# A change to a kernel

A Trainium2 kernel in raw Bass. Each change is traced through the code before it is run; then its result is given, and at the end why.

## The inputs

From the reference program:

~~~python
kernel_name = 'mk_cond_resid_d1_seqx_r2_bba3f0'
_drawn_inputs = setup_inputs
def setup_inputs(seed: int=0):
    np.random.seed(seed)
    _w = jnp.asarray
    def _rec_inputs():
        import jax
        import jax.numpy as jnp
        _rk = jax.random.key(seed)
        x = -0.000125 + 0.9999 * jax.random.normal(jax.random.fold_in(_rk, 1), (16, 512, 512), jnp.float32)
        _lenS = 512 - jax.random.randint(jax.random.fold_in(_rk, 7), (16,), 0, max(1, 512 // 4) + 1, jnp.int32)
        _lenS2 = 512 - jax.random.randint(jax.random.fold_in(_rk, 8), (16,), 0, max(1, 512 // 4) + 1, jnp.int32)
        cond_1024 = -0.00493535 + 1.00056 * jax.random.normal(jax.random.fold_in(_rk, 11), (16, 512), jnp.float32)
        return (x, cond_1024)
    x, cond_1024 = _rec_inputs()
    def _L0_cond_setup():
        import jax, jax.numpy as jnp
        import numpy as np
        import math
        N, T, D, H = (64, 256, 512, 512)
        key = jax.random.key(seed)
        k1, k2, k3, k4 = jax.random.split(key, 4)
        x = jax.random.normal(k1, (N, T, D), dtype=jnp.float32)
        h0 = jax.random.normal(k2, (N, H), dtype=jnp.float32)
        Wx = jax.random.normal(k3, (D, 4 * H), dtype=jnp.float32) / math.sqrt(D)
        Wh = jax.random.normal(k4, (H, 4 * H), dtype=jnp.float32) / math.sqrt(H)
        b = jnp.zeros((4 * H,), dtype=jnp.float32)
        return {'x': x, 'h0': h0, 'Wx': Wx, 'Wh': Wh, 'b': b}
    _L0_cond_all = _L0_cond_setup()
    _L0_cond_in = {k: v for k, v in _L0_cond_all.items() if k in ('Wx', 'Wh', 'b')}
    del _L0_cond_all
    return {'x': x, 'cond_1024': cond_1024, 'L0_cond_Wx': _L0_cond_in['Wx'], 'L0_cond_Wh': _L0_cond_in['Wh'], 'L0_cond_b': _L0_cond_in['b']}
def setup_inputs(seed=0):
    import zlib
    import numpy as np
    out = dict(_drawn_inputs(seed))
    spreads = {'L0_cond_b': (0.0, 0.1)}
    factors = {}
    for name, (base, spread) in spreads.items():
        noise = np.random.default_rng([zlib.crc32(name.encode()), seed]).standard_normal(out[name].shape)
        drawn = base * np.exp(spread * noise) if base else spread * noise
        out[name] = jnp.asarray(drawn.astype(out[name].dtype))
    for name, factor in factors.items():
        out[name] = (out[name] * factor).astype(out[name].dtype)
    return out
~~~

## The kernel

This version passes the check below.

~~~python
from contextlib import ExitStack
import concourse.bass as bass
from concourse import mybir
ALU = mybir.AluOpType
ACT = mybir.ActivationFunctionType
AX = mybir.AxisListType
F32 = mybir.dt.float32
F16 = mybir.dt.float16
BF16 = mybir.dt.bfloat16
I32 = mybir.dt.int32
TINY = 2.0 ** -60
G, Q, C, B = 4, 4, 4, 16
NG = 2
CHUNK = 16
QUARTER = 4
QUARTERS = CHUNK // QUARTER
GATE_ORDER = (3, 1, 0, 2)
def lstm_kernel(nc, x, h0, wx, wh, bias, out):
    P, T = out.shape[0], out.shape[1]
    F = C * B
    CHUNKS = T // CHUNK
    HALF = CHUNK // 2
    GL = 256
    assert P == 128 and T % CHUNK == 0 and CHUNKS >= 2 and x.shape[1] == T // 2
    with ExitStack() as ctx:
        def sb(name, shape, dt):
            return ctx.enter_context(nc.sbuf_tensor(name, shape, dt))
        def psum(name, shape, dt):
            return ctx.enter_context(nc.psum_tensor(name, shape, dt))
        def sem(name):
            return ctx.enter_context(nc.semaphore(name))
        w32 = {k: sb(f"{k}32", [128, C, NG * Q, GL], F32) for k in ("wx", "wh")}
        w_high = {k: sb(f"{k}_high", [128, C, NG * Q, GL], F16) for k in ("wx", "wh")}
        w_low = {k: sb(f"{k}_low", [128, C, NG * Q, GL], F16) for k in ("wx", "wh")}
        b_rows = sb("b_rows", [128, NG, GL], F32)
        h0_feat = sb("h0_feat", [128, C, B], F32)
        ones = sb("ones", [128, 128], F32)
        ones_16 = sb("ones_16", [128, 128], BF16)
        w_tops = sb("w_tops", [128, 2, C], F32)
        tops = sb("tops", [128, 3], F32)
        bounds = sb("bounds", [128, 3], F32)
        exponents = sb("exponents", [128, 3], I32)
        scale_bits = sb("scale_bits", [128, 3], I32)
        inverse_bits = sb("inverse_bits", [128, 3], I32)
        wx_scale, wh_scale, h0_scale = (scale_bits[:, n:n + 1].bitcast(F32) for n in range(3))
        wx_inverse, wh_inverse = (inverse_bits[:, n:n + 1].bitcast(F32) for n in range(2))
        half_scale = sb("half_scale", [128, 2], F32)
        top_scale = sb("top_scale", [128, 1], F32)
        h0_cap = sb("h0_cap", [128, 1], F32)
        factors = sb("factors", [128, 4], F32)
        x_tops = sb("x_tops", [128, 4], F32)
        x_top = sb("x_top", [128, 1], BF16)
        x_bound = sb("x_bound", [128, 1], F32)
        x_exponent = sb("x_exponent", [128, 1], I32)
        x_scale_bits = sb("x_scale_bits", [128, 1], I32)
        acc_scale = sb("acc_scale", [128, 1], F32)
        scales = [sb(f"scales{i}", [128, 4], F32) for i in range(2)]
        inverses = [sb(f"inverses{i}", [128, 4], I32) for i in range(2)]
        x_ring = [sb(f"x_ring{i}", [128, CHUNK // 2, 2 * F], F32) for i in range(2)]
        x_halves = sb("x_halves", [128, CHUNK // 2, C, 2, 2 * B], F16)
        step_mask = sb("step_mask", [128, 2], F32)
        out_ring = [sb(f"out_ring{i}", [128, HALF, F], F32) for i in range(2)]
        h_halves = [sb(f"h_halves{i}", [128, C, 3, B], F16) for i in range(2)]
        h_feat = [sb(f"h_feat{i}", [128, C, B], F32) for i in range(2)]
        turned = [sb(f"turned{n}", [128, 8, 2, B], F32) for n in range(NG)]
        o_preact = [sb(f"o_preact{n}", [128, 2, B], F32) for n in range(NG)]
        gates = [[sb(f"gates{p}{n}", [128, 5, 2 * B], F32) for n in range(NG)] for p in range(2)]
        products = [sb(f"products{n}", [128, 2, 2 * B], F32) for n in range(NG)]
        o_gate = [sb(f"o_gate{n}", [128, 2 * B], F32) for n in range(NG)]
        acc = [psum(f"acc{p}", [128, NG, 512], F32) for p in range(2)]
        x_acc = [psum(f"x_acc{i}", [128, NG, GL], F32) for i in range(2)]
        wx_sums = acc[1][:, 1, 0:4]
        wh_sums = acc[0][:, 1, 0:4]
        mailbox = [psum(f"mailbox{n}", [128, 512], F32) for n in range(NG)]
        preact = [mailbox[n][:, 0:96].rearrange("p (k b) -> p k b", b=B) for n in range(NG)]
        cell = [mailbox[n][:, 128:128 + 2 * B] for n in range(NG)]
        x_sums = mailbox[1][:, 256:257]
        cell_tanh = [mailbox[n][:, 480:480 + 2 * B] for n in range(NG)]
        w_loaded = {k: [sem(f"{k}_loaded{c}") for c in range(C)] for k in ("wx", "wh")}
        b_loaded = sem("b_loaded")
        h0_loaded = sem("h0_loaded")
        x_loaded = [sem(f"x_loaded{i}") for i in range(2)]
        out_free = [sem(f"out_free{i}") for i in range(2)]
        ones_ready = sem("ones_ready")
        zeroed = sem("zeroed")
        dve_setup = sem("dve_setup")
        tops_ready = sem("tops_ready")
        sums_ready = sem("sums_ready")
        wx_scale_ready = sem("wx_scale_ready")
        wh_scale_ready = sem("wh_scale_ready")
        wx_high_done = sem("wx_high_done")
        wh_high_done = sem("wh_high_done")
        wx_low_done = sem("wx_low_done")
        wh_low_done = sem("wh_low_done")
        b_ready = sem("b_ready")
        x_tops_done = sem("x_tops_done")
        x_top_ready = sem("x_top_ready")
        x_sum_ready = sem("x_sum_ready")
        x_scale_ready = sem("x_scale_ready")
        scale_step = sem("scale_step")
        x_high_ready = sem("x_high_ready")
        x_ready = sem("x_ready")
        acc_opened = sem("acc_opened")
        bias_placed = sem("bias_placed")
        x_summed = sem("x_summed")
        acc_filled = sem("acc_filled")
        mask_cleared = sem("mask_cleared")
        mask_ready = sem("mask_ready")
        acc_ready = sem("acc_ready")
        turned_ready = sem("turned_ready")
        preact_ready = sem("preact_ready")
        gates_ready = sem("gates_ready")
        o_preact_ready = [sem(f"o_preact_ready{n}") for n in range(NG)]
        o_ready = sem("o_ready")
        products_ready = sem("products_ready")
        cell_ready = sem("cell_ready")
        cell_kept = sem("cell_kept")
        h_parts_ready = [sem(f"h_parts_ready{n}") for n in range(NG)]
        h_high_ready = sem("h_high_ready")
        h_feat_ready = sem("h_feat_ready")
        h_ready = sem("h_ready")
        out_ready = sem("out_ready")
        block = ctx.enter_context(nc.Block())
        @block.sync
        def _(sp):
            for c in range(C):
                sp.dma_start(w32["wx"][:, c, 0:Q], wx[:, c, 0:Q]).then_inc(w_loaded["wx"][c], 16)
            sp.dma_start(x_ring[0][:], x[:, 0:CHUNK // 2, :]).then_inc(x_loaded[0], 16)
            for c in range(C):
                sp.dma_start(w32["wh"][:, c, 0:Q], wh[:, c, 0:Q]).then_inc(w_loaded["wh"][c], 16)
            sp.dma_start(x_ring[1][:], x[:, CHUNK // 2:CHUNK, :]).then_inc(x_loaded[1], 16)
            for first in range(0, T, QUARTER):
                chunk, at = divmod(first, CHUNK)
                half, slot = divmod(at, HALF)
                sp.wait_ge(out_ready, first + QUARTER)
                sp.dma_start(out[:, first:first + QUARTER, :], out_ring[half][:, slot:slot + QUARTER]).then_inc(out_free[half], 16)
                if chunk + 2 < CHUNKS:
                    ahead = first // 2 + CHUNK
                    sp.dma_start(x_ring[chunk % 2][:, at // 2:at // 2 + QUARTER // 2], x[:, ahead:ahead + QUARTER // 2, :])\
                        .then_inc(x_loaded[chunk % 2], 16)
            for half in range(2):
                sp.wait_ge(out_free[half], 32 * CHUNKS + 1)
        @block.gpsimd
        def _(pool):
            pool.memset(ones[:], 1.0).then_inc(ones_ready, 1)
            pool.memset(ones_16[:], 1.0).then_inc(ones_ready, 1)
            for p in range(2):
                pool.memset(h_halves[p][:], 0.0).then_inc(zeroed, 1)
                for n in range(NG):
                    pool.memset(gates[p][n][:], 0.0).then_inc(zeroed, 1)
            for half in range(2):
                pool.memset(out_ring[half][:], 0.0).then_inc(out_free[half], 1)
            for parity in range(2):
                pool.memset(step_mask[:, parity:parity + 1], parity).then_inc(mask_cleared, 1)
            pool.wait_ge(mask_cleared, 2)
            for j in range(Q):
                for parity in range(2):
                    pool.memset(step_mask[32 * j:32 * j + B, parity:parity + 1], 1 - parity).then_inc(mask_ready, 1)
            pool.wait_ge(mask_ready, 2 * Q)
            for half in range(2):
                pool.wait_ge(out_free[half], 1)
            for t in range(T):
                pool.wait_ge(turned_ready, NG * t + 1)
                pool.tensor_tensor(o_preact[0][:], turned[0][:, 6:8, 0, :], turned[0][:, 6:8, 1, :], ALU.add)\
                    .then_inc(o_preact_ready[0], 1)
                par = t % 2
                following = (t + 1) // CHUNK % 2
                if t + 1 < T and (t + 1) % CHUNK == 0 or t == 0:
                    pool.wait_ge(x_scale_ready, (t + 1) // CHUNK + 1)
                for n in range(NG):
                    pool.wait_ge(o_ready, NG * t + n + 1)
                    pool.tensor_scalar(o_gate[n][:], gates[par][n][:, 4, :], 1.0, scales[following][:, 1:2], ALU.add, ALU.mult)\
                        .then_inc(h_parts_ready[n], 1)
        @block.scalar
        def _(act):
            for c in range(C):
                act.dma_start(w32["wx"][:, c, Q:], wx[:, c, Q:]).then_inc(w_loaded["wx"][c], 16)
            act.dma_start(h0_feat[:], h0).then_inc(h0_loaded, 16)
            for c in range(C):
                act.dma_start(w32["wh"][:, c, Q:], wh[:, c, Q:]).then_inc(w_loaded["wh"][c], 16)
            act.dma_start(b_rows[:], bias).then_inc(b_loaded, 16)
            def high_of_w(k, n, c, done):
                act.activation(w_high[k][:, c, :, 0:64], w32[k][:, c, :, 0:64], ACT.Copy, scale=scale_bits[:, n:n + 1].bitcast(F32))
                act.activation(w_high[k][:, c, :, 64:GL], w32[k][:, c, :, 64:GL], ACT.Copy, scale=half_scale[:, n:n + 1])\
                    .then_inc(done, 1)
            act.wait_ge(wx_scale_ready, 1)
            for c in range(C):
                high_of_w("wx", 0, c, wx_high_done)
            def high_of_x(chunk, q):
                two = slice(QUARTER // 2 * q, QUARTER // 2 * (q + 1))
                act.activation(x_halves[:, two, :, 0, :], x_ring[chunk % 2][:, two, :].rearrange("p t (c b) -> p t c b", b=2 * B),
                               ACT.Copy, scale=scales[chunk % 2][:, 0:1]).then_inc(x_high_ready, 1)
            rescale = [act.alloc_register(f"rescale{p}") for p in range(2)]
            b_scale = [act.alloc_register(f"b_scale{p}") for p in range(2)]
            act.wait_ge(wh_scale_ready, 1)
            high_of_w("wh", 1, 0, wh_high_done)
            act.wait_ge(x_loaded[0], 16)
            act.wait_ge(x_scale_ready, 1)
            high_of_x(0, 0)
            high_of_w("wh", 1, 1, wh_high_done)
            high_of_x(0, 1)
            high_of_w("wh", 1, 2, wh_high_done)
            high_of_w("wh", 1, 3, wh_high_done)
            act.reg_load(rescale[0], inverses[0][0:1, 3:4])
            act.reg_load(b_scale[0], scales[0][0:1, 3:4].bitcast(I32))
            def place_bias(pair):
                act.activation(x_acc[pair % 2][:], b_rows[:], ACT.Copy, scale=b_scale[2 * pair // CHUNK % 2]).then_inc(bias_placed, 1)
            def fill(t):
                act.activation(acc[t % 2][:, :, 0:GL], x_acc[t // 2 % 2][:], ACT.Copy, scale=step_mask[:, t % 2:t % 2 + 1])\
                    .then_inc(acc_filled, 1)
            act.wait_ge(b_ready, 1)
            act.wait_ge(acc_opened, 2 * NG + 2)
            place_bias(0)
            place_bias(1)
            act.wait_ge(mask_ready, 2 * Q)
            act.wait_ge(x_summed, 1)
            fill(0)
            for t in range(T):
                par = t % 2
                chunk, at = divmod(t, CHUNK)
                if t % 2 == 1 and t + 3 < T:
                    act.wait_ge(acc_filled, t + 1)
                    place_bias((t + 3) // 2)
                if t + 1 < T:
                    if t % 2 == 1:
                        act.wait_ge(x_summed, (t + 1) // 2 + 1)
                    fill(t + 1)
                def three_gates(n):
                    act.wait_ge(preact_ready, NG * t + n + 1)
                    act.activation(gates[par][n][:, 1:4, :], preact[n].rearrange("p (g c) b -> p g (c b)", c=2), ACT.Tanh,
                                   scale=rescale[chunk % 2]).then_inc(gates_ready, 1)
                def last_gate(n):
                    act.wait_ge(o_preact_ready[n], t + 1)
                    act.activation(gates[par][n][:, 4, :], o_preact[n][:].rearrange("p c b -> p (c b)"), ACT.Tanh,
                                   scale=rescale[chunk % 2]).then_inc(o_ready, 1)
                def tanh_of_cell(n):
                    act.wait_ge(cell_ready, NG * t + n + 1)
                    act.activation(cell_tanh[n], cell[n], ACT.Tanh, scale=0.5)\
                        .then_inc(h_parts_ready[n], 1)
                three_gates(0)
                last_gate(0)
                three_gates(1)
                tanh_of_cell(0)
                last_gate(1)
                tanh_of_cell(1)
                if chunk == 0 and at in (0, 1):
                    high_of_x(chunk, at + 2)
                if at in (11, 12, 13, 14) and chunk + 1 < CHUNKS:
                    if at == 11:
                        act.wait_ge(x_scale_ready, chunk + 2)
                        act.reg_load(rescale[(chunk + 1) % 2], inverses[(chunk + 1) % 2][0:1, 3:4])
                        act.reg_load(b_scale[(chunk + 1) % 2], scales[(chunk + 1) % 2][0:1, 3:4].bitcast(I32))
                        act.wait_ge(x_loaded[(chunk + 1) % 2], 16 + 16 * QUARTERS * ((chunk + 1) // 2))
                    high_of_x(chunk + 1, at - 11)
        @block.tensor
        def _(pe):
            pe.wait_ge(ones_ready, 2)
            pe.wait_ge(tops_ready, 1)
            pe.matmul(wx_sums[:, 0:1], ones[:], tops[:, 0:1], start=True, stop=True).then_inc(sums_ready, 1)
            pe.wait_ge(x_top_ready, 1)
            pe.matmul(x_sums, ones_16[:], x_top[:], start=True, stop=True).then_inc(x_sum_ready, 1)
            pe.wait_ge(tops_ready, 2)
            pe.matmul(wh_sums[:, 1:3], ones[:], tops[:, 1:3], start=True, stop=True).then_inc(sums_ready, 1)
            def input_part(pair, of):
                for c in of:
                    for half, w in ((0, w_high["wx"]), (1, w_high["wx"]), (0, w_low["wx"])):
                        for j in range(Q):
                            last = pe.matmul(x_acc[pair % 2][32 * j:32 * j + 32], x_halves[:, pair % (CHUNK // 2), c, half],
                                             w[:, c].rearrange("p (n q) g -> p q n g", q=Q)[:, j],
                                             start=False, stop=False, skip_group_check=True)
                return last
            def recurrent_low(par, n, of):
                for c in of:
                    for j in range(Q):
                        pe.matmul(acc[par][32 * j:32 * j + 32, n, 0:GL], h_halves[1 - par][:, c, 0:2], w_low["wh"][:, c, n * Q + j],
                                  start=False, stop=False, skip_group_check=True)
            def recurrent_high(par, n, of):
                for c in of:
                    for j in range(Q):
                        last = pe.matmul(acc[par][32 * j:32 * j + 32, n, 0:GL], h_halves[1 - par][:, c, 1:3], w_high["wh"][:, c, n * Q + j],
                                         start=False, stop=c == C - 1, skip_group_check=True)
                return last
            pe.wait_ge(wx_low_done, C)
            pe.wait_ge(zeroed, 6)
            for p in range(2):
                for n in range(NG):
                    for j in range(Q):
                        opened = pe.matmul(acc[p][32 * j:32 * j + 32, n, 0:GL], h_halves[0][:, 0, 0:2], w_high["wx"][:, 0, j],
                                           start=True, stop=False, skip_group_check=True)
                    opened.then_inc(acc_opened, 1)
            for i in range(2):
                for j in range(Q):
                    opened = pe.matmul(x_acc[i][32 * j:32 * j + 32], h_halves[0][:, 0, 0:2],
                                       w_high["wx"][:, 0].rearrange("p (n q) g -> p q n g", q=Q)[:, j],
                                       start=True, stop=False, skip_group_check=True)
                opened.then_inc(acc_opened, 1)
            pe.wait_ge(x_ready, 1)
            pe.wait_ge(bias_placed, 1)
            input_part(0, (0, 1, 2, 3)).then_inc(x_summed, 1)
            pe.wait_ge(bias_placed, 2)
            input_part(1, (0, 1))
            pe.wait_ge(acc_filled, 1)
            pe.wait_ge(h_ready, NG)
            for c in range(C):
                pe.wait_ge(wh_low_done, c + 1)
                recurrent_low(0, 0, (c,))
                first = recurrent_high(0, 0, (c,))
                recurrent_low(0, 1, (c,))
                second = recurrent_high(0, 1, (c,))
                if c == C - 1:
                    first.then_inc(acc_ready, 1)
                    second.then_inc(acc_ready, 1)
            for t in range(T):
                par = t % 2
                chunk, at = divmod(t, CHUNK)
                if t > 0:
                    pe.wait_ge(h_high_ready, NG * t + 1)
                    recurrent_low(par, 0, (0, 1))
                    recurrent_low(par, 1, (0, 1))
                    pe.wait_ge(h_ready, NG * t + 1)
                    recurrent_high(par, 0, (0, 1))
                    pe.wait_ge(h_high_ready, NG * t + 2)
                    recurrent_low(par, 0, (2, 3))
                    pe.wait_ge(h_ready, NG * t + 2)
                    recurrent_high(par, 0, (2, 3)).then_inc(acc_ready, 1)
                    recurrent_high(par, 1, (0, 1))
                    recurrent_low(par, 1, (2, 3))
                    recurrent_high(par, 1, (2, 3)).then_inc(acc_ready, 1)
                if at == 6 and chunk + 1 < CHUNKS:
                    pe.wait_ge(x_top_ready, chunk + 2)
                    pe.matmul(x_sums, ones_16[:], x_top[:], start=True, stop=True).then_inc(x_sum_ready, 1)
                if t + 1 < T:
                    pair = (t + 3) // 2
                    if 2 * pair >= T:
                        pe.wait_ge(acc_filled, t + 2)
                    elif t % 2 == 1:
                        if at == 13:
                            pe.wait_ge(x_ready, QUARTERS * (chunk + 1) + 1)
                        pe.wait_ge(bias_placed, pair + 1)
                        input_part(pair, (0,))
                        pe.wait_ge(acc_filled, t + 2)
                        input_part(pair, (1,))
                    else:
                        input_part(pair, (2,))
                        pe.wait_ge(acc_filled, t + 2)
                        input_part(pair, (3,)).then_inc(x_summed, 1)
        @block.vector
        def _(dve):
            count = [0]
            def then(ins):
                count[0] += 1
                ins.then_inc(dve_setup, 1)
                dve.wait_ge(dve_setup, count[0])
            def search_w(k, n, c):
                dve.wait_ge(w_loaded[k][c], 32)
                dve.tensor_reduce(w_tops[:, n, c:c + 1], w32[k][:, c], AX.XY, ALU.max, apply_absolute_value=True)\
                    .then_inc(dve_setup, 1)
                count[0] += 1
            def scale_of(sums, a, b):
                then(dve.tensor_scalar(bounds[:, a:b], sums[:, a:b], TINY, None, ALU.max))
                then(dve.tensor_scalar(exponents[:, a:b], bounds[:, a:b].bitcast(I32), 0x7F800000, None, ALU.bitwise_and))
                dve.tensor_scalar(scale_bits[:, a:b], exponents[:, a:b], -1.0, float((127 + 14 + 127) << 23), ALU.mult, ALU.add)
                then(dve.tensor_scalar(inverse_bits[:, a:b], exponents[:, a:b], float(-(14 << 23)), None, ALU.add))
            def low_of_w(k, n, c, high_done, done):
                dve.wait_ge(high_done, c + 1)
                dve.scalar_tensor_tensor(w_low[k][:, c, :, 0:64], w32[k][:, c, :, 0:64], scale_bits[:, n:n + 1].bitcast(F32),
                                         w_high[k][:, c, :, 0:64], ALU.mult, ALU.subtract)
                dve.scalar_tensor_tensor(w_low[k][:, c, :, 64:GL], w32[k][:, c, :, 64:GL], half_scale[:, n:n + 1],
                                         w_high[k][:, c, :, 64:GL], ALU.mult, ALU.subtract).then_inc(done, 1)
            for c in range(C):
                search_w("wx", 0, c)
            dve.wait_ge(dve_setup, count[0])
            dve.tensor_reduce(tops[:, 0:1], w_tops[:, 0], AX.X, ALU.max).then_inc(tops_ready, 1)
            dve.wait_ge(x_loaded[0], 16)
            dve.tensor_reduce(x_top[:], x_ring[0][:], AX.XY, ALU.max, apply_absolute_value=True).then_inc(x_top_ready, 1)
            dve.wait_ge(sums_ready, 1)
            scale_of(wx_sums, 0, 1)
            dve.tensor_scalar(half_scale[:, 0:1], wx_scale, 0.5, None, ALU.mult).then_inc(wx_scale_ready, 1)
            dve.wait_ge(h0_loaded, 16)
            then(dve.tensor_reduce(tops[:, 2:3], h0_feat[:], AX.XY, ALU.max, apply_absolute_value=True))
            dve.wait_ge(wx_scale_ready, 1)
            for c in range(C):
                search_w("wh", 1, c)
            dve.wait_ge(dve_setup, count[0])
            dve.tensor_reduce(tops[:, 1:2], w_tops[:, 1], AX.X, ALU.max).then_inc(tops_ready, 1)
            def x_bound_of():
                dve.tensor_scalar(x_bound[:], x_sums, TINY, None, ALU.max).then_inc(scale_step, 1)
            def x_exponent_of():
                dve.tensor_scalar(x_exponent[:], x_bound[:].bitcast(I32), 0x7F800000, None, ALU.bitwise_and).then_inc(scale_step, 1)
            def x_scale_of():
                dve.tensor_scalar(x_scale_bits[:], x_exponent[:], -1.0, float((127 + 14 + 127) << 23), ALU.mult, ALU.add)\
                    .then_inc(scale_step, 1)
            def acc_scale_of():
                dve.tensor_scalar(acc_scale[:], x_scale_bits[:].bitcast(F32), wx_scale, top_scale[:], ALU.mult, ALU.min)\
                    .then_inc(scale_step, 1)
            def scales_of(par):
                dve.tensor_scalar(scales[par][:], factors[:], acc_scale[:], None, ALU.mult).then_inc(scale_step, 1)
            def inverses_of(par):
                dve.tensor_scalar(inverses[par][:], scales[par][:].bitcast(I32), -1.0, float(254 << 23), ALU.mult, ALU.add)\
                    .then_inc(x_scale_ready, 1)
            dve.wait_ge(x_sum_ready, 1)
            x_bound_of()
            dve.wait_ge(scale_step, 1)
            x_exponent_of()
            dve.wait_ge(scale_step, 2)
            x_scale_of()
            low_of_w("wx", 0, 0, wx_high_done, wx_low_done)
            dve.wait_ge(sums_ready, 2)
            scale_of(wh_sums, 1, 3)
            dve.tensor_scalar(half_scale[:, 1:2], wh_scale, 0.5, None, ALU.mult).then_inc(wh_scale_ready, 1)
            low_of_w("wx", 0, 1, wx_high_done, wx_low_done)
            dve.tensor_scalar(top_scale[:], wh_scale, 2.0 ** 13, None, ALU.mult)
            dve.tensor_scalar(h0_cap[:], wh_scale, h0_scale, None, ALU.mult)
            dve.tensor_copy(factors[:, 0:1], wx_inverse)
            dve.tensor_scalar(factors[:, 1:2], wh_inverse, 0.5, None, ALU.mult)
            dve.tensor_copy(factors[:, 2:3], wh_inverse)
            then(dve.memset(factors[:, 3:4], 1.0))
            dve.wait_ge(scale_step, 3)
            acc_scale_of()
            dve.wait_ge(scale_step, 4)
            then(dve.tensor_scalar(acc_scale[:], acc_scale[:], h0_cap[:], None, ALU.min))
            scales_of(0)
            dve.wait_ge(scale_step, 5)
            inverses_of(0)
            low_of_w("wx", 0, 2, wx_high_done, wx_low_done)
            low_of_w("wx", 0, 3, wx_high_done, wx_low_done)
            dve.wait_ge(zeroed, 6)
            dve.wait_ge(x_scale_ready, 1)
            dve.tensor_scalar(h_halves[1][:, :, 1, :], h0_feat[:], scales[0][:, 2:3], None, ALU.mult).then_inc(h_high_ready, NG)
            dve.wait_ge(h_high_ready, NG)
            dve.scalar_tensor_tensor(h_halves[1][:, :, 2, :], h0_feat[:], scales[0][:, 2:3], h_halves[1][:, :, 1, :],
                                     ALU.mult, ALU.subtract).then_inc(h_ready, NG)
            dve.wait_ge(b_loaded, 16)
            dve.tensor_scalar(b_rows[:, :, 64:GL], b_rows[:, :, 64:GL], 0.5, None, ALU.mult).then_inc(b_ready, 1)
            def low_of_x(chunk, q):
                two = slice(QUARTER // 2 * q, QUARTER // 2 * (q + 1))
                halves = x_halves[:, two].rearrange("p t c s b -> p (t c) s b")
                dve.wait_ge(x_high_ready, QUARTERS * chunk + q + 1)
                dve.scalar_tensor_tensor(halves[:, :, 1, :], x_ring[chunk % 2][:, two, :].rearrange("p t (c b) -> p (t c) b", b=2 * B),
                                         scales[chunk % 2][:, 0:1], halves[:, :, 0, :], ALU.mult, ALU.subtract).then_inc(x_ready, 1)
            low_of_x(0, 0)
            for c in range(C):
                low_of_w("wh", 1, c, wh_high_done, wh_low_done)
            low_of_x(0, 1)
            for t in range(T):
                par = t % 2
                chunk, at = divmod(t, CHUNK)
                later = (chunk + 1) % 2
                following = (t + 1) // CHUNK % 2
                nth = [NG * t + n + 1 for n in range(NG)]
                def turn(n):
                    dve.wait_ge(acc_ready, nth[n])
                    dve.transpose(turned[n][:].rearrange("p g s b -> p (g s b)"), acc[par][:, n, 0:GL]).then_inc(turned_ready, 1)
                def add_three(n):
                    dve.wait_ge(turned_ready, nth[n])
                    dve.tensor_tensor(preact[n], turned[n][:, 0:6, 0, :], turned[n][:, 0:6, 1, :], ALU.add)\
                        .then_inc(preact_ready, 1)
                def add_last(n):
                    dve.tensor_tensor(o_preact[n][:], turned[n][:, 6:8, 0, :], turned[n][:, 6:8, 1, :], ALU.add)\
                        .then_inc(o_preact_ready[n], 1)
                def gate_products(n):
                    dve.wait_ge(gates_ready, nth[n])
                    dve.scalar_tensor_tensor(products[n][:], gates[par][n][:, 2:4, :], 1.0, gates[par][n][:, 0:2, :],
                                             ALU.add, ALU.mult).then_inc(products_ready, 1)
                def new_cell(n):
                    dve.wait_ge(products_ready, nth[n])
                    dve.scalar_tensor_tensor(cell[n], products[n][:, 0, :], 0.5, products[n][:, 1, :],
                                             ALU.mult, ALU.add).then_inc(cell_ready, 1)
                def keep_cell(n):
                    dve.scalar_tensor_tensor(gates[1 - par][n][:, 0, :], products[n][:, 0, :], 0.5, products[n][:, 1, :],
                                             ALU.mult, ALU.add).then_inc(cell_kept, 1)
                def high_of_h(n):
                    og, ct = (k.rearrange("p (c b) -> p c b", b=B) for k in (o_gate[n][:], cell_tanh[n]))
                    dve.wait_ge(h_parts_ready[n], 2 * (t + 1))
                    dve.tensor_tensor(h_halves[par][:, 2 * n:2 * n + 2, 1, :], og, ct, ALU.mult).then_inc(h_high_ready, 1)
                def full_h(n):
                    og, ct = (k.rearrange("p (c b) -> p c b", b=B) for k in (o_gate[n][:], cell_tanh[n]))
                    dve.tensor_tensor(h_feat[par][:, 2 * n:2 * n + 2, :], og, ct, ALU.mult).then_inc(h_feat_ready, 1)
                def low_of_h(n):
                    cs = slice(2 * n, 2 * n + 2)
                    dve.wait_ge(h_feat_ready, nth[n])
                    dve.tensor_tensor(h_halves[par][:, cs, 2, :], h_feat[par][:, cs, :], h_halves[par][:, cs, 1, :], ALU.subtract)\
                        .then_inc(h_ready, 1)
                turn(0)
                add_three(0)
                turn(1)
                gate_products(0)
                if at == 6 and chunk + 1 < CHUNKS:
                    dve.wait_ge(x_sum_ready, chunk + 2)
                add_three(1)
                new_cell(0)
                add_last(1)
                gate_products(1)
                high_of_h(0)
                new_cell(1)
                full_h(0)
                keep_cell(0)
                low_of_h(0)
                high_of_h(1)
                full_h(1)
                keep_cell(1)
                low_of_h(1)
                dve.wait_ge(cell_kept, NG * (t + 1))
                half, slot = divmod(at, HALF)
                if slot == 0:
                    dve.wait_ge(out_free[half], 32 * chunk + 1)
                x_now = x_ring[chunk % 2][:, at // 2, :].rearrange("p (c s b) -> p c s b", s=2, b=B)[:, :, at % 2, :]
                dve.scalar_tensor_tensor(out_ring[half][:, slot, :].rearrange("p (c b) -> p c b", b=B), h_feat[par][:],
                                         inverses[following][:, 2:3].bitcast(F32), x_now, ALU.mult, ALU.add).then_inc(out_ready, 1)
                if chunk == 0 and at in (1, 2):
                    low_of_x(chunk, at + 1)
                if chunk + 1 == CHUNKS:
                    continue
                if at in (1, 2, 3, 4):
                    if at == 1:
                        dve.wait_ge(x_loaded[later], 16 + 16 * QUARTERS * ((chunk + 1) // 2))
                    q = at - 1
                    dve.tensor_reduce(x_tops[:, q:q + 1], x_ring[later][:, QUARTER // 2 * q:QUARTER // 2 * (q + 1), :], AX.XY, ALU.max,
                                      apply_absolute_value=True).then_inc(x_tops_done, 1)
                elif at == 5:
                    dve.wait_ge(x_tops_done, QUARTERS * (chunk + 1))
                    dve.tensor_reduce(x_top[:], x_tops[:], AX.X, ALU.max).then_inc(x_top_ready, 1)
                elif at == 6:
                    x_bound_of()
                elif at == 7:
                    dve.wait_ge(scale_step, 5 * chunk + 6)
                    x_exponent_of()
                    dve.wait_ge(scale_step, 5 * chunk + 7)
                    x_scale_of()
                elif at == 8:
                    dve.wait_ge(scale_step, 5 * chunk + 8)
                    acc_scale_of()
                elif at == 9:
                    dve.wait_ge(scale_step, 5 * chunk + 9)
                    scales_of(later)
                elif at == 10:
                    dve.wait_ge(scale_step, 5 * chunk + 10)
                    inverses_of(later)
                elif at in (12, 13, 14, 15):
                    low_of_x(chunk + 1, at - 12)
def kernel(**inputs):
    import numpy as np
    from concourse import bacc
    from concourse.bass_utils import run_bass_kernel_spmd
    nc = bacc.Bacc("TRN2", target_bir_lowering=False, num_devices=1)
    x = np.asarray(inputs["x"])
    T = x.shape[1]
    def features_first(a):
        return a.reshape(B, -1, Q, C, 32).transpose(2, 4, 1, 3, 0).reshape(128, -1, C * B)
    def weight_tiles(w):
        w = w.reshape(Q, C, 32, G, Q, NG, 2, 32)[:, :, :, GATE_ORDER]
        return w.transpose(0, 2, 1, 5, 4, 3, 6, 7).reshape(128, C, NG * Q, 256)
    def bias_rows(b):
        rows = b.reshape(G, Q, NG, 2, 32)[list(GATE_ORDER)].transpose(1, 2, 0, 3, 4).reshape(Q, 1, NG, 256)
        return rows.repeat(2 * B, axis=1).reshape(128, NG, 256)
    laid = {
        "x": features_first(x).reshape(128, T // 2, 2, C, B).transpose(0, 1, 3, 2, 4).reshape(128, T // 2, 2 * C * B),
        "h0": features_first(np.asarray(inputs["cond_1024"])[:, None]).reshape(128, C, B),
        "wx": weight_tiles(np.asarray(inputs["L0_cond_Wx"])),
        "wh": weight_tiles(np.asarray(inputs["L0_cond_Wh"])),
        "b": bias_rows(np.asarray(inputs["L0_cond_b"])),
    }
    arrays, args = {}, []
    for name, a in laid.items():
        a = np.ascontiguousarray(a)
        arrays[f"in_{name}"] = a
        args.append(nc.dram_tensor(f"in_{name}", a.shape, mybir.dt.from_np(a.dtype), kind="ExternalInput").ap())
    args.append(nc.dram_tensor("out_0", (128, T, C * B), F32, kind="ExternalOutput").ap())
    lstm_kernel(nc, *args)
    r = run_bass_kernel_spmd(nc, [arrays], core_ids=[0])
    y = np.asarray(r.results[0]["out_0"])
    return np.ascontiguousarray(y.reshape(Q, 32, T, C, B).transpose(4, 2, 0, 3, 1).reshape(B, T, Q * C * 32))
~~~

## The check

Each version is built for the chip and then run in the instruction-level simulator with its race detector on. The run must end, and the outputs must be finite and agree with the reference within bounds. A version can fail by a data race, a semaphore race, a deadlock, NaN or inf, wrong values, a read of memory that it has not written, or a refusal by the build. The simulator fills memory that was never written with NaN and refuses most reads of bytes that still belong to an earlier tile. The race detector takes semaphore waits and drains, with what follows from them, as order. Queue order serves between TensorE's matmuls and transposes, except in the row-tile case below; on another engine it does not order a compute instruction's write after an earlier compute instruction's read, whatever the distance. It also counts as data races, when nothing orders them, two engines on one PSUM bank and 32-partition quadrant, reads included; two matmuls from different row tiles of one tiling mode into one bank and quadrant; and two Pool instructions in which different Q7 cores both read or both write the same 16 partitions, the cores being counted from each operand's start partition. A wait on an engine's compute instruction covers its earlier compute instructions. Most reads of SBUF or PSUM bytes last written under another tensor's name are refused, padding included.

## Change 1, to the kernel above

~~~diff
--- before.py
+++ after.py
@@ -14,6 +14,7 @@
 CHUNK = 16
 QUARTER = 4
 QUARTERS = CHUNK // QUARTER
+PE_LOW = 3
 GATE_ORDER = (3, 1, 0, 2)
 def lstm_kernel(nc, x, h0, wx, wh, bias, out):
     P, T = out.shape[0], out.shape[1]
@@ -36,6 +37,9 @@
         h0_feat = sb("h0_feat", [128, C, B], F32)
         ones = sb("ones", [128, 128], F32)
         ones_16 = sb("ones_16", [128, 128], BF16)
+        diagonal = sb("diagonal", [128, 128], I32)
+        minus_unit = sb("minus_unit", [128, 128], F16)
+        wx_units = [sb(f"wx_unit{k}", [128, 128], F32) for k in range(2)]
         w_tops = sb("w_tops", [128, 2, C], F32)
         tops = sb("tops", [128, 3], F32)
         bounds = sb("bounds", [128, 3], F32)
@@ -68,13 +72,18 @@
         products = [sb(f"products{n}", [128, 2, 2 * B], F32) for n in range(NG)]
         o_gate = [sb(f"o_gate{n}", [128, 2 * B], F32) for n in range(NG)]
         acc = [psum(f"acc{p}", [128, NG, 512], F32) for p in range(2)]
-        x_acc = [psum(f"x_acc{i}", [128, NG, GL], F32) for i in range(2)]
-        wx_sums = acc[1][:, 1, 0:4]
-        wh_sums = acc[0][:, 1, 0:4]
+        x_accs = psum("x_accs", [128, 2, NG, GL], F32)
+        x_acc = [x_accs[:, i] for i in range(2)]
         mailbox = [psum(f"mailbox{n}", [128, 512], F32) for n in range(NG)]
         preact = [mailbox[n][:, 0:96].rearrange("p (k b) -> p k b", b=B) for n in range(NG)]
         cell = [mailbox[n][:, 128:128 + 2 * B] for n in range(NG)]
+        wx_sums = mailbox[0][:, 256:260]
         x_sums = mailbox[1][:, 256:257]
+        wh_sums = mailbox[1][:, 260:264]
+        rooms = [acc[p][:].rearrange("p b (q g) -> p b q g", g=GL) for p in range(2)]
+        rooms.append(x_accs[:].rearrange("p b n g -> p b n g"))
+        room_of = (0, 1, 2, 0, 1, 0)
+        room_free = (0, 0, 0, 1, 2, 4)
         cell_tanh = [mailbox[n][:, 480:480 + 2 * B] for n in range(NG)]
         w_loaded = {k: [sem(f"{k}_loaded{c}") for c in range(C)] for k in ("wx", "wh")}
         b_loaded = sem("b_loaded")
@@ -91,6 +100,12 @@
         wx_high_done = sem("wx_high_done")
         wh_high_done = sem("wh_high_done")
         wx_low_done = sem("wx_low_done")
+        wx_last_high = sem("wx_last_high")
+        wx_last_low = sem("wx_last_low")
+        diagonal_ready = sem("diagonal_ready")
+        minus_ready = sem("minus_ready")
+        units_ready = sem("units_ready")
+        low_placed = sem("low_placed")
         wh_low_done = sem("wh_low_done")
         b_ready = sem("b_ready")
         x_tops_done = sem("x_tops_done")
@@ -100,7 +115,6 @@
         scale_step = sem("scale_step")
         x_high_ready = sem("x_high_ready")
         x_ready = sem("x_ready")
-        acc_opened = sem("acc_opened")
         bias_placed = sem("bias_placed")
         x_summed = sem("x_summed")
         acc_filled = sem("acc_filled")
@@ -144,6 +158,7 @@
         def _(pool):
             pool.memset(ones[:], 1.0).then_inc(ones_ready, 1)
             pool.memset(ones_16[:], 1.0).then_inc(ones_ready, 1)
+            pool.iota(diagonal[:], [[1, 128]], base=0, channel_multiplier=-1).then_inc(diagonal_ready, 1)
             for p in range(2):
                 pool.memset(h_halves[p][:], 0.0).then_inc(zeroed, 1)
                 for n in range(NG):
@@ -159,6 +174,10 @@
             pool.wait_ge(mask_ready, 2 * Q)
             for half in range(2):
                 pool.wait_ge(out_free[half], 1)
+            pool.wait_ge(wx_scale_ready, 1)
+            for cols, scale in ((slice(0, 64), scale_bits[:, 0:1].bitcast(F32)), (slice(64, GL), half_scale[:, 0:1])):
+                pool.tensor_scalar(w_high["wx"][:, C - 1, :, cols], w32["wx"][:, C - 1, :, cols], scale, None, ALU.mult)\
+                    .then_inc(wx_last_high, 1)
             for t in range(T):
                 pool.wait_ge(turned_ready, NG * t + 1)
                 pool.tensor_tensor(o_preact[0][:], turned[0][:, 6:8, 0, :], turned[0][:, 6:8, 1, :], ALU.add)\
@@ -183,38 +202,51 @@
                 act.activation(w_high[k][:, c, :, 0:64], w32[k][:, c, :, 0:64], ACT.Copy, scale=scale_bits[:, n:n + 1].bitcast(F32))
                 act.activation(w_high[k][:, c, :, 64:GL], w32[k][:, c, :, 64:GL], ACT.Copy, scale=half_scale[:, n:n + 1])\
                     .then_inc(done, 1)
-            act.wait_ge(wx_scale_ready, 1)
-            for c in range(C):
-                high_of_w("wx", 0, c, wx_high_done)
             def high_of_x(chunk, q):
                 two = slice(QUARTER // 2 * q, QUARTER // 2 * (q + 1))
                 act.activation(x_halves[:, two, :, 0, :], x_ring[chunk % 2][:, two, :].rearrange("p t (c b) -> p t c b", b=2 * B),
                                ACT.Copy, scale=scales[chunk % 2][:, 0:1]).then_inc(x_high_ready, 1)
             rescale = [act.alloc_register(f"rescale{p}") for p in range(2)]
             b_scale = [act.alloc_register(f"b_scale{p}") for p in range(2)]
+            def place_bias(pair):
+                act.activation(x_acc[pair % 2], b_rows[:], ACT.Copy, scale=b_scale[2 * pair // CHUNK % 2]).then_inc(bias_placed, 1)
+            def fill(t):
+                act.activation(acc[t % 2][:, :, 0:GL], x_acc[t // 2 % 2], ACT.Copy, scale=step_mask[:, t % 2:t % 2 + 1])\
+                    .then_inc(acc_filled, 1)
+            def take_low(k):
+                c, n = divmod(k, NG)
+                act.wait_ge(low_placed, k + 1)
+                act.activation(w_low["wx"][:, c, n * Q:(n + 1) * Q].rearrange("p (b q) g -> p b q g", q=2), rooms[room_of[k]], ACT.Copy)\
+                    .then_inc(wx_low_done, 1)
+            act.wait_ge(wx_scale_ready, 1)
+            high_of_w("wx", 0, 0, wx_high_done)
+            high_of_w("wx", 0, 1, wx_high_done)
+            take_low(0)
+            high_of_w("wx", 0, 2, wx_high_done)
+            take_low(1)
+            take_low(2)
+            take_low(3)
             act.wait_ge(wh_scale_ready, 1)
             high_of_w("wh", 1, 0, wh_high_done)
+            take_low(4)
             act.wait_ge(x_loaded[0], 16)
             act.wait_ge(x_scale_ready, 1)
             high_of_x(0, 0)
-            high_of_w("wh", 1, 1, wh_high_done)
-            high_of_x(0, 1)
-            high_of_w("wh", 1, 2, wh_high_done)
-            high_of_w("wh", 1, 3, wh_high_done)
             act.reg_load(rescale[0], inverses[0][0:1, 3:4])
             act.reg_load(b_scale[0], scales[0][0:1, 3:4].bitcast(I32))
-            def place_bias(pair):
-                act.activation(x_acc[pair % 2][:], b_rows[:], ACT.Copy, scale=b_scale[2 * pair // CHUNK % 2]).then_inc(bias_placed, 1)
-            def fill(t):
-                act.activation(acc[t % 2][:, :, 0:GL], x_acc[t // 2 % 2][:], ACT.Copy, scale=step_mask[:, t % 2:t % 2 + 1])\
-                    .then_inc(acc_filled, 1)
             act.wait_ge(b_ready, 1)
-            act.wait_ge(acc_opened, 2 * NG + 2)
+            act.wait_ge(wx_low_done, 3)
             place_bias(0)
             place_bias(1)
+            high_of_w("wh", 1, 1, wh_high_done)
+            take_low(5)
+            high_of_w("wh", 1, 2, wh_high_done)
+            high_of_x(0, 1)
             act.wait_ge(mask_ready, 2 * Q)
             act.wait_ge(x_summed, 1)
+            act.wait_ge(wx_low_done, 2 * PE_LOW)
             fill(0)
+            high_of_w("wh", 1, 3, wh_high_done)
             for t in range(T):
                 par = t % 2
                 chunk, at = divmod(t, CHUNK)
@@ -259,8 +291,29 @@
             pe.matmul(wx_sums[:, 0:1], ones[:], tops[:, 0:1], start=True, stop=True).then_inc(sums_ready, 1)
             pe.wait_ge(x_top_ready, 1)
             pe.matmul(x_sums, ones_16[:], x_top[:], start=True, stop=True).then_inc(x_sum_ready, 1)
+            def place_low(k):
+                c, n = divmod(k, NG)
+                room = rooms[room_of[k]]
+                if room_free[k] > 0:
+                    pe.wait_ge(wx_low_done, room_free[k])
+                for unit, cols in enumerate((slice(0, 64), slice(64, GL))):
+                    for b in range(2):
+                        q = n * Q + 2 * b
+                        pe.matmul(room[:, b, :, cols], wx_units[unit][:], w32["wx"][:, c, q:q + 2, cols], start=True, stop=False,
+                                  skip_group_check=True)
+                pe.wait_ge(wx_high_done, c + 1)
+                for b in range(2):
+                    q = n * Q + 2 * b
+                    last = pe.matmul(room[:, b], minus_unit[:], w_high["wx"][:, c, q:q + 2], start=False, stop=True, skip_group_check=True)
+                last.then_inc(low_placed, 1)
+            pe.wait_ge(minus_ready, 1)
+            pe.wait_ge(units_ready, 2)
+            for k in range(4):
+                place_low(k)
             pe.wait_ge(tops_ready, 2)
             pe.matmul(wh_sums[:, 1:3], ones[:], tops[:, 1:3], start=True, stop=True).then_inc(sums_ready, 1)
+            for k in range(4, 2 * PE_LOW):
+                place_low(k)
             def input_part(pair, of):
                 for c in of:
                     for half, w in ((0, w_high["wx"]), (1, w_high["wx"]), (0, w_low["wx"])):
@@ -280,23 +333,15 @@
                         last = pe.matmul(acc[par][32 * j:32 * j + 32, n, 0:GL], h_halves[1 - par][:, c, 1:3], w_high["wh"][:, c, n * Q + j],
                                          start=False, stop=c == C - 1, skip_group_check=True)
                 return last
-            pe.wait_ge(wx_low_done, C)
             pe.wait_ge(zeroed, 6)
-            for p in range(2):
-                for n in range(NG):
-                    for j in range(Q):
-                        opened = pe.matmul(acc[p][32 * j:32 * j + 32, n, 0:GL], h_halves[0][:, 0, 0:2], w_high["wx"][:, 0, j],
-                                           start=True, stop=False, skip_group_check=True)
-                    opened.then_inc(acc_opened, 1)
-            for i in range(2):
-                for j in range(Q):
-                    opened = pe.matmul(x_acc[i][32 * j:32 * j + 32], h_halves[0][:, 0, 0:2],
-                                       w_high["wx"][:, 0].rearrange("p (n q) g -> p q n g", q=Q)[:, j],
-                                       start=True, stop=False, skip_group_check=True)
-                opened.then_inc(acc_opened, 1)
             pe.wait_ge(x_ready, 1)
             pe.wait_ge(bias_placed, 1)
-            input_part(0, (0, 1, 2, 3)).then_inc(x_summed, 1)
+            pe.wait_ge(wx_low_done, 4)
+            input_part(0, (0, 1))
+            pe.wait_ge(wx_last_low, 1)
+            input_part(0, (3,))
+            pe.wait_ge(wx_low_done, 2 * PE_LOW)
+            input_part(0, (2,)).then_inc(x_summed, 1)
             pe.wait_ge(bias_placed, 2)
             input_part(1, (0, 1))
             pe.wait_ge(acc_filled, 1)
@@ -334,6 +379,8 @@
                     if 2 * pair >= T:
                         pe.wait_ge(acc_filled, t + 2)
                     elif t % 2 == 1:
+                        if t == 1:
+                            pe.wait_ge(x_ready, 2)
                         if at == 13:
                             pe.wait_ge(x_ready, QUARTERS * (chunk + 1) + 1)
                         pe.wait_ge(bias_placed, pair + 1)
@@ -361,24 +408,27 @@
                 then(dve.tensor_scalar(exponents[:, a:b], bounds[:, a:b].bitcast(I32), 0x7F800000, None, ALU.bitwise_and))
                 dve.tensor_scalar(scale_bits[:, a:b], exponents[:, a:b], -1.0, float((127 + 14 + 127) << 23), ALU.mult, ALU.add)
                 then(dve.tensor_scalar(inverse_bits[:, a:b], exponents[:, a:b], float(-(14 << 23)), None, ALU.add))
-            def low_of_w(k, n, c, high_done, done):
-                dve.wait_ge(high_done, c + 1)
+            def low_of_w(k, n, c, done):
                 dve.scalar_tensor_tensor(w_low[k][:, c, :, 0:64], w32[k][:, c, :, 0:64], scale_bits[:, n:n + 1].bitcast(F32),
                                          w_high[k][:, c, :, 0:64], ALU.mult, ALU.subtract)
                 dve.scalar_tensor_tensor(w_low[k][:, c, :, 64:GL], w32[k][:, c, :, 64:GL], half_scale[:, n:n + 1],
                                          w_high[k][:, c, :, 64:GL], ALU.mult, ALU.subtract).then_inc(done, 1)
+            dve.wait_ge(diagonal_ready, 1)
+            dve.tensor_scalar(minus_unit[:], diagonal[:], 0.0, -1.0, ALU.is_equal, ALU.mult).then_inc(minus_ready, 1)
             for c in range(C):
                 search_w("wx", 0, c)
             dve.wait_ge(dve_setup, count[0])
             dve.tensor_reduce(tops[:, 0:1], w_tops[:, 0], AX.X, ALU.max).then_inc(tops_ready, 1)
-            dve.wait_ge(x_loaded[0], 16)
-            dve.tensor_reduce(x_top[:], x_ring[0][:], AX.XY, ALU.max, apply_absolute_value=True).then_inc(x_top_ready, 1)
+            dve.wait_ge(h0_loaded, 16)
+            then(dve.tensor_reduce(tops[:, 2:3], h0_feat[:], AX.XY, ALU.max, apply_absolute_value=True))
             dve.wait_ge(sums_ready, 1)
             scale_of(wx_sums, 0, 1)
             dve.tensor_scalar(half_scale[:, 0:1], wx_scale, 0.5, None, ALU.mult).then_inc(wx_scale_ready, 1)
-            dve.wait_ge(h0_loaded, 16)
-            then(dve.tensor_reduce(tops[:, 2:3], h0_feat[:], AX.XY, ALU.max, apply_absolute_value=True))
+            dve.tensor_scalar(wx_units[0][:], diagonal[:], 0.0, wx_scale, ALU.is_equal, ALU.mult).then_inc(units_ready, 1)
             dve.wait_ge(wx_scale_ready, 1)
+            dve.tensor_scalar(wx_units[1][:], diagonal[:], 0.0, half_scale[:, 0:1], ALU.is_equal, ALU.mult).then_inc(units_ready, 1)
+            dve.wait_ge(x_loaded[0], 16)
+            dve.tensor_reduce(x_top[:], x_ring[0][:], AX.XY, ALU.max, apply_absolute_value=True).then_inc(x_top_ready, 1)
             for c in range(C):
                 search_w("wh", 1, c)
             dve.wait_ge(dve_setup, count[0])
@@ -404,11 +454,9 @@
             x_exponent_of()
             dve.wait_ge(scale_step, 2)
             x_scale_of()
-            low_of_w("wx", 0, 0, wx_high_done, wx_low_done)
             dve.wait_ge(sums_ready, 2)
             scale_of(wh_sums, 1, 3)
             dve.tensor_scalar(half_scale[:, 1:2], wh_scale, 0.5, None, ALU.mult).then_inc(wh_scale_ready, 1)
-            low_of_w("wx", 0, 1, wx_high_done, wx_low_done)
             dve.tensor_scalar(top_scale[:], wh_scale, 2.0 ** 13, None, ALU.mult)
             dve.tensor_scalar(h0_cap[:], wh_scale, h0_scale, None, ALU.mult)
             dve.tensor_copy(factors[:, 0:1], wx_inverse)
@@ -422,16 +470,16 @@
             scales_of(0)
             dve.wait_ge(scale_step, 5)
             inverses_of(0)
-            low_of_w("wx", 0, 2, wx_high_done, wx_low_done)
-            low_of_w("wx", 0, 3, wx_high_done, wx_low_done)
+            dve.wait_ge(b_loaded, 16)
+            dve.tensor_scalar(b_rows[:, :, 64:GL], b_rows[:, :, 64:GL], 0.5, None, ALU.mult).then_inc(b_ready, 1)
+            dve.wait_ge(wx_last_high, 2)
+            low_of_w("wx", 0, C - 1, wx_last_low)
             dve.wait_ge(zeroed, 6)
             dve.wait_ge(x_scale_ready, 1)
             dve.tensor_scalar(h_halves[1][:, :, 1, :], h0_feat[:], scales[0][:, 2:3], None, ALU.mult).then_inc(h_high_ready, NG)
             dve.wait_ge(h_high_ready, NG)
             dve.scalar_tensor_tensor(h_halves[1][:, :, 2, :], h0_feat[:], scales[0][:, 2:3], h_halves[1][:, :, 1, :],
                                      ALU.mult, ALU.subtract).then_inc(h_ready, NG)
-            dve.wait_ge(b_loaded, 16)
-            dve.tensor_scalar(b_rows[:, :, 64:GL], b_rows[:, :, 64:GL], 0.5, None, ALU.mult).then_inc(b_ready, 1)
             def low_of_x(chunk, q):
                 two = slice(QUARTER // 2 * q, QUARTER // 2 * (q + 1))
                 halves = x_halves[:, two].rearrange("p t c s b -> p (t c) s b")
@@ -440,8 +488,8 @@
                                          scales[chunk % 2][:, 0:1], halves[:, :, 0, :], ALU.mult, ALU.subtract).then_inc(x_ready, 1)
             low_of_x(0, 0)
             for c in range(C):
-                low_of_w("wh", 1, c, wh_high_done, wh_low_done)
-            low_of_x(0, 1)
+                dve.wait_ge(wh_high_done, c + 1)
+                low_of_w("wh", 1, c, wh_low_done)
             for t in range(T):
                 par = t % 2
                 chunk, at = divmod(t, CHUNK)
@@ -507,7 +555,7 @@
                 x_now = x_ring[chunk % 2][:, at // 2, :].rearrange("p (c s b) -> p c s b", s=2, b=B)[:, :, at % 2, :]
                 dve.scalar_tensor_tensor(out_ring[half][:, slot, :].rearrange("p (c b) -> p c b", b=B), h_feat[par][:],
                                          inverses[following][:, 2:3].bitcast(F32), x_now, ALU.mult, ALU.add).then_inc(out_ready, 1)
-                if chunk == 0 and at in (1, 2):
+                if chunk == 0 and at in (0, 1, 2):
                     low_of_x(chunk, at + 1)
                 if chunk + 1 == CHUNKS:
                     continue
~~~

### Trace

1. The hunks in order.
- Constant `PE_LOW = 3`.
- SBUF: `diagonal`, `minus_unit` and two `wx_units`, 512 + 256 + 1024 = 1792 bytes per partition. The weights take 128 KiB and the rest is small, so space is not close.
- PSUM: `x_acc` becomes one tensor `x_accs`. `wx_sums` moves from acc[1] to mailbox[0], columns 256:260. `wh_sums` moves from acc[0] to mailbox[1], columns 260:264. New `rooms`, `room_of`, `room_free`.
- Semaphores: six added, `acc_opened` removed.
- Pool: an iota, and w_high of wx chunk 3.
- ACT: w_high of wx chunks 0..2, six `take_low`, reordered setup.
- PE: `place_low`, no opening matmuls, `input_part(0, ...)` split, a wait at t == 1.
- DVE: units, reordered setup, low part of wx chunk 3 only, `low_of_x(0, 1)` moved to step 0.

2. PSUM layout. acc[p] is 2·512·4 = 4096 bytes, two banks each, so four. `x_accs` is 2·2·256·4 = 4096 bytes, two banks. The mailboxes are one bank each. The total is 8 banks. rooms[0] has shape [128, 2, 2, 256], with b the bank; in x_accs the index i is the bank. Each `room[:, b]` is exactly one 2 KiB bank, and a 512-column output fits.

3. Room reuse. k = 0..5 use rooms 0, 1, 2, 0, 1, 0. k = 3 waits for wx_low_done 1 (take 0), k = 4 for 2 (take 1), and k = 5 for 4 (take 3). Every reuse is ordered after the read that empties it. `place_bias` writes x_accs after wx_low_done 3, so after take 2, and `fill(0)` follows wx_low_done 6. The rooms are sound as to races.

4. Deadlock? ACT makes high parts 0 and 1, then take 0, high 2, takes 1 to 3. PE does place 0..3, where place 3 needs only take 0, then waits `tops_ready` 2, which DVE gives after its wh search. DVE then needs sums_ready 2 from PE and gives wh_scale_ready. ACT continues with wh chunk 0 and take 4; place 4 needs wx_high_done 3, already given. `fill(0)` needs x_summed, which needs x_ready 1, bias_placed 1, wx_last_low and six takes, and none of these wait on the fourth wh high part behind `fill(0)`. There is no cycle.

5. Moved sums: who else uses mailbox[1] in setup? PE writes `x_sums` (column 256) and later `pe.matmul(wh_sums[:, 1:3], ...)` (columns 261:263). DVE reads `x_sums` in `x_bound_of()`. Before, wh_sums lay in acc[0], another bank. The question is whether DVE's read of x_sums is ordered with PE's write of wh_sums.
- DVE order: x_top_ready; the four wh searches; `tensor_reduce(tops[:, 1:2], ...)` which increments tops_ready to 2; `wait_ge(x_sum_ready, 1)`; `x_bound_of()`, incrementing scale_step; later `wait_ge(sums_ready, 2)`.
- PE order: x_sums matmul, place 0..3, `wait_ge(tops_ready, 2)`, wh_sums matmul.

tops_ready 2 is signalled by the instruction before `x_bound_of()`, so it does not cover that read. PE's other waits between the x_sums matmul and there are minus_ready, units_ready 2, wx_high_done 2 and wx_low_done 1. wx_high_done and wx_low_done come from ACT, which up to take 0 has waited only on wx_scale_ready and low_placed. None follows `x_bound_of()`. In the other direction, DVE's wait on x_sum_ready covers only the first matmul, and sums_ready 2 is awaited after the read.

So the read at column 256 and the write at 261:263 are unordered on all four quadrants of one bank. The bytes are disjoint, but the Trainium skill's PSUM page says that two engines on one bank and quadrant collide even at disjoint columns, and the check counts that as a data race. This is a fault by order alone, and it does not depend on timing if the detector goes by semaphores.

6. The other moved sum: wx_sums in mailbox[0]. DVE reads it after sums_ready 1. The next mailbox[0] accesses are in the main loop (`add_three(0)` and later ACT). PE writes nothing else there. It closes with `dve.wait_ge(sums_ready, 1)`.

7. Accumulation in `place_low`. For one bank b, unit 0 writes columns 0:64 of both q with start=True, then unit 1 writes columns 64:256 with start=True, then `minus_unit` over all 512 columns with start=False. The PSUM page states that a first matmul clears the written bits of the whole 2 KiB bank, not the data. So unit 1's matmul clears the bits of columns 0:64, and the third matmul overwrites there instead of adding.
For k = 0, `w_low` columns 0:64 become −w_high rather than w·scale − w_high. In `input_part`, x_high·w_high + x_low·w_high − x_high·w_high leaves only x_low·w_high: the first of the four gates loses chunks 0..2 of its input sum. That is a finite, large error. `skip_group_check=True` leaves it to run.

8. Removed openings. The acc and x_acc bits must be set when ACT's fills and biases are added to. The last matmul in each bank of a room writes all its columns, setting all bits, and all rooms are used. Later matmuls have start=False. This holds.

9. New operands. The iota gives column minus partition, so `is_equal` 0 is the diagonal; DVE waits diagonal_ready. `wx_units[0]` needs scale_bits, whose write precedes a `then(...)` wait. `wx_units[1]` follows `wait_ge(wx_scale_ready, 1)`. PE waits units_ready 2 and minus_ready, and wx loads are covered through tops_ready. Pool reads w32 and scale_bits after wx_scale_ready, both in SBUF, so the engine may reach them. DVE waits wx_last_high 2 before chunk 3's low part; PE waits wx_last_low.

10. `low_of_x(0, 1)` at step 0 gives x_ready 2. PE first uses pair 2 at t = 1, behind `pe.wait_ge(x_ready, 2)`; pair 1 lies in quarter 0. That closes. `b_rows` is scaled before `b_ready`, as ACT awaits.

11. Weighing. Two faults stand. The bank conflict of step 5 is met in setup on any schedule under the detector's ordering, before any output exists. The written-bit fault of step 7 would give wrong values at the final comparison, if the run got there. The forecast is a data race on mailbox[1], between the wh_sums matmul and DVE's read of x_sums, with wrong values behind it.

Verdict before the run: it fails with a data race (chance of passing: 3 in 100).

### Result

The version failed with a data race.

~~~text
PsumBankConflict: PSUM bank conflict (core 0): PE WRITE(mailbox1) and the earlier DVE READ(mailbox1) both use PSUM bank 7, partitions 0-31, and nothing orders them: the earlier instruction is DVE instruction #21 and engine PE is only synchronized with DVE instructions through #20.
Prior Instruction I-59366 : DVE TensorScalarPtr wait:S[x_sum_ready]>=1 out=[dt.float32@x_bound_set:[[1, 128], [1, 1]]] in=[dt.float32@mailbox1_set+256:[[512, 128], [1, 1]], 0.0000000000000000008673617379884035] op0=AluOpType.max reverse0=False op1=AluOpType.bypass reverse1=False apply_transpose=False is_tensor_scalar_addr=False is_scalar_tensor_tensor=False is_tensor_tensor_scan=False negate_second_output=False  update:S[scale_step]++1
Current Instruction I-11335 :  PE Matmult wait:S[tops_ready]>=2 out=[dt.float32@mailbox1_set+261:[[512, 128], [1, 2]]] in=[dt.float32@tops_set+1:[[3, 128], [1, 2]], dt.float32@ones_set:[[128, 128], [1, 128]]] start_tensor_calc=True stop_tensor_calc=True tile_size=(128, 128) tile_position=(0, 0)  update:S[sums_ready]++1
~~~

## Trying a fix

Step 5 found it: bank 7 is `mailbox1`, DVE #21 is `x_bound_of()`, and `tops_ready` 2 covers only #20. `mailbox[0]` suits `wh_sums`, since DVE's setup read of `wx_sums` there precedes #20. Step 7's second clearing start in each bank is mended too.

~~~diff
--- before.py
+++ after.py
@@ -80,5 +80,5 @@
         wx_sums = mailbox[0][:, 256:260]
         x_sums = mailbox[1][:, 256:257]
-        wh_sums = mailbox[1][:, 260:264]
+        wh_sums = mailbox[0][:, 260:264]
         rooms = [acc[p][:].rearrange("p b (q g) -> p b q g", g=GL) for p in range(2)]
         rooms.append(x_accs[:].rearrange("p b n g -> p b n g"))
@@ -300,5 +300,5 @@
                     for b in range(2):
                         q = n * Q + 2 * b
-                        pe.matmul(room[:, b, :, cols], wx_units[unit][:], w32["wx"][:, c, q:q + 2, cols], start=True, stop=False,
+                        pe.matmul(room[:, b, :, cols], wx_units[unit][:], w32["wx"][:, c, q:q + 2, cols], start=unit == 0, stop=False,
                                   skip_group_check=True)
                 pe.wait_ge(wx_high_done, c + 1)
~~~

DVE's setup read of `wx_sums` precedes the `tops_ready` 2 signal, and its read of `wh_sums` waits for `sums_ready` 2, so bank 6 is ordered both ways. Columns 260:264 are free there. With one start per bank, unit 1 overwrites columns whose bits are clear, and `minus_unit` then adds everywhere. No wait is added, so no new deadlock arises. The remaining risk is an unseen race in the reordered setup. Chance of passing: 84 in 100.

The patched version passed the check.

The pass confirms that the two edits together give an ordered setup and outputs within bounds (the patched version was not run on a chip). Moving `wh_sums` cures the race without a new wait and gives up nothing of the change. Another place to mend was PE: `pe.wait_ge(scale_step, 1)` before the `wh_sums` matmul, at the price of one more wait. `start=unit == 0` follows from the written-bit rule, but no run tested it alone.

## Why change 1 failed

The deciding rule, in the check's text and on the Trainium skill's PSUM page, goes by bank and 32-partition quadrant, not by column. In the first kernel the same `pe.wait_ge(tops_ready, 2)` sufficed because `wh_sums` lay in `acc[0]`, another bank.

A chip can be harmed too: by the same page, the hardware does not arbitrate, it raises `PSUM_COLLISION`, and colliding reads mostly return wrong data. Whether the two overlap in a given execution is not run.

The trace in hindsight. Step 5 decided it, with the pair and the missing order that the message prints.

Step 7 named a second fault, in the written bits of columns 0:64. The patched version does not have it: unit 1 finds clear bits in columns 64:256 and overwrites, and the third matmul adds everywhere. Wrong values from this fault were never seen, since the race stopped the only run that had it. The failing result settles the doubt of step 5 only. The pass agrees with the closings of steps 3, 4 and 6, whose lines the patch leaves as they were, apart from the `wh_sums` matmul that now shares the bank of step 6.

To carry over. When a change moves a small PSUM tensor into a bank that another one uses, check each engine's access to the whole bank and quadrant against the waits, and ask whether the instruction that signals comes before or after the other tensor's last access.
